# A change to a kernel

A Trainium2 kernel in raw Bass for eight cores. Each change is traced through the code before it is run; then its result is given, and at the end why.

## The inputs

From the reference program:

~~~python
kernel_name = 'mk_recurrent_d1_jaxref_2048_30f04d'
~~~

The reference program's inputs, by name, type and shape, before any split over the cores:

~~~text
L0_attn_x: float32 [8, 2048, 2048]
L0_attn_Wq: float32 [2048, 2048]
L0_attn_Wk: float32 [512, 2048]
L0_attn_Wv: float32 [512, 2048]
L0_attn_Wo: float32 [2048, 2048]
L0_attn_q_norm_w: float32 [128]
L0_attn_k_norm_w: float32 [128]
L0_attn_Wrq: float32 [384, 2048]
L0_attn_Wrk: float32 [384, 2048]
L0_attn_graph_scale: float32 [12]
L0_ffn_gate_w: float32 [5632, 2048]
L0_ffn_up_w: float32 [5632, 2048]
L0_ffn_down_w: float32 [2048, 5632]
L0_ffn_gate_s: float32 [5632]
L0_ffn_up_s: float32 [5632]
L0_ffn_down_s: float32 [2048]
~~~

## The kernel

This version passes the check below. Parts that the changes do not touch are left out, as marked.

~~~python
import numpy as np
import ml_dtypes
from contextlib import ExitStack
import concourse.bass as bass
import concourse.mybir as mybir
from concourse.bass_utils import run_bass_kernel_spmd
F32 = mybir.dt.float32
BF16 = mybir.dt.bfloat16
AF = mybir.ActivationFunctionType
ALU = mybir.AluOpType
AX = mybir.AxisListType
S = 2048
# ... lines 13 to 17 left out
NIC = INTER // 128
# ... lines 19 to 37 left out
NSTEP = NIC
# ... lines 39 to 49 left out
NGO = 4
# ... lines 51 to 113 left out
def build_program():
# ... lines 115 to 145 left out
    with ExitStack() as L0:
# ... lines 147 to 152 left out
        gates_c, ups_c = cf[:, 17:17 + NIC], cf[:, 17 + NIC:17 + 2 * NIC]
        qnw_eff = sbuf("c_qnweff", [128, 1], F32)
        gs_half = sbuf("c_gshalf", [128, 1], F32)
        gsb = sbuf("c_gsb", [128, 12], F32)
        actcst = sbuf("c_actcst", [128, 8], F32)
        lnst = sbuf("st_ln", [128, 4 * 32], F32)
        maxq2 = sbuf("st_maxq2", [128, 64], F32)
        mst = sbuf("st_m", [128, 20], F32)
        mrb = sbuf("st_mrb", [128, 80], F32)
        kv2 = sbuf("st_kv2", [128, 8], F32)
        kvm = sbuf("st_kvm", [128, 4], F32)
        rst = sbuf("st_r", [128, 12], F32)
        rm = sbuf("st_rm", [128, 6], F32)
        rbc = sbuf("st_rbc", [128, 24], F32)
        rb12 = sbuf("st_rb12", [128, 12], F32)
        bneg = sbuf("st_bneg", [128, 64], F32)
        for i, v in enumerate((EPS_LN, EPS_RMS, 1e-30, BMARGIN2)):
            nc.const_aps.register(F32, v, actcst[:, i:i + 1])
        abase = (nc.sbuf_base + 31) // 32 * 32
        arena = sbuf("arena", [128, 204 * KB // 2], BF16)
        at = lambda n, kb, sh, dt: nc.alloc_sbuf_tensor_at(n, sh, dt, offset=abase + kb * KB)
        xn = at("xn", 0, [128, NEC * S], BF16)
        ring = at("ring", 64, [128, NSLOT * PIECE], BF16)
        hfm2 = at("hfm2", 132, [128, 20 * 1024], BF16)
        sg = at("sg", 88, [128, 2 * 1024], F32)
        downs_b = at("downs_b", 88, [128, 2 * 512], F32)
        xs1 = at("xs1", 104, [128, 3 * 4096], BF16)
        xs2 = at("xs2", 176, [128, 2 * 4096], BF16)
        snap = at("snap", 128, [128, 2 * 512], F32)
        snap1 = at("snap1", 172, [128, 512], F32)
        snap2 = at("snap2", 202, [128, 512], F32)
        w52 = [at("w52_0", 192, [128, 2048], BF16), at("w52_1", 96, [128, 2048], BF16)]
        w67 = [at("w67_0", 196, [128, 2048], BF16), at("w67_1", 100, [128, 2048], BF16)]
        w1 = [at("w1_0", 200, [128, 1024], BF16), at("w1_1", 174, [128, 1024], BF16)]
# ... lines 187 to 192 stand in the diff
        bres = [at(f"bres{i}", (76, 104, 108, 112, 116, 120, 124, 176, 180)[i], [128, PIECE], BF16)
                for i in range(9)]
        bstr = at("bstr", 192, [128, NSB * 1024], BF16)
        c21 = at("c21", 202, [128, 512], F32)
        xt = at("xt", 88, [128, 4 * E], F32)
        xnt = at("xnt", 120, [128, 2 * E], BF16)
        vst = [at("vst0", 128, [128, 4 * 512], BF16), at("vst1", 192, [128, 4 * 512], BF16)]
        cosf = at("cosf", 132, [128, S], F32)
        sinf = at("sinf", 140, [128, S], F32)
        usq = at("usq", 148, [128, 2 * 1024], BF16)
        usq2 = at("usq2", 152, [128, 2 * 1024], BF16)
        urs = at("urs", 156, [128, 2 * 1024], F32)
        uln = at("uln", 164, [128, 1024], F32)
        uhat = at("uhat", 168, [128, 2 * 1024], BF16)
        ut1 = at("ut1", 172, [128, 1024], F32)
        ut2 = at("ut2", 200, [128, 1024], F32)
        wvs = at("wvs", 176, [128, 4 * PIECE], BF16)
        uout = at("uout", 192, [128, 4 * 1024], BF16)
        rout = at("rout", 96, [128, 4 * 1024], BF16)
        kvt = at("kvt", 0, [128, 8 * 2048], BF16)
        rkn = at("rkn", 32, [128, 8 * 512], BF16)
        rks = at("rks", 112, [128, 4 * 1024], BF16)
        qg = [at("qg0", 104, [128, 8 * 512], BF16), at("qg1", 96, [128, 8 * 512], BF16)]
        oring = at("oring", 64, [128, NOS * PIECE], BF16)
        rqn = [at("rqn0", 176, [128, 8 * 512], BF16), at("rqn1", 40, [128, 8 * 512], BF16)]
        rqs = [at("rqs0", 120, [128, 4 * 512], BF16), at("rqs1", 48, [128, 4 * 512], BF16)]
        pt = at("pt", 52, [128, 3 * 2048], BF16)
        ob = at("ob", 128, [128, 2 * NH * 512], BF16)
        acc = at("acc", 160, [128, 1024], F32)
        hilo = at("hilo", 200, [128, 2 * 1024], BF16)
        rcp = at("rcp", 164, [128, 2 * 512], F32)
        wtmp = at("wtmp", 168, [128, 2 * 512], F32)
        gws = [at("gw0", 172, [128, 4 * 512], BF16), at("gw1", 124, [128, 4 * 512], BF16)]
        xw = at("xw", 184, [128, NXW * 512], F32)
# ... lines 227 to 233 left out
        with ExitStack() as PC:
            fps = PC.enter_context(nc.psum_tensor("f_ps", [128, 4096], F32))
# ... lines 236 to 252 left out
        rS = [sem(f"rS{i}") for i in range(2)]
        bA = sem("bA"); bO = sem("bO"); bL = sem("bL"); bN = sem("bN"); bD = sem("bD")
        bP = sem("bP"); bB = sem("bB")
        fP = sem("fP"); fA = sem("fA"); fC = sem("fC"); fW = sem("fW"); fX = sem("fX")
        fSi = sem("fSi"); fH = sem("fH"); xnS = sem("xnS"); xnL = sem("xnL")
        fD = sem("fD"); dT = sem("dT"); dV = sem("dV"); gE = sem("gE")
        dA = sem("dA"); dB = sem("dB"); dC = sem("dC"); dO = sem("dO"); wC = sem("wC")
        bresL = [sem(f"bresL_{i}") for i in range(9)]; sL = [sem(f"sL{i}") for i in range(NSB)]
        b11L = [sem(f"b11L{i}") for i in range(NPC)]
        gS = [sem(f"gS{i}") for i in range(NGO)]
        kL = sem("kL"); qL = [sem("qL0"), sem("qL1")]; rL = [sem("rL0"), sem("rL1")]
        eC = sem("eC"); eEx = sem("eEx"); eTr = sem("eTr"); eQ = sem("eQ")
        eSc = sem("eSc"); eRc = sem("eRc"); eNo = sem("eNo")
        eSm = sem("eSm"); eAc = sem("eAc"); eHl = sem("eHl")
        oC = sem("oC"); oL = [sem(f"oL{i}") for i in range(NOS)]; oW = sem("oW"); oT = sem("oT"); oV = sem("oV"); oY = sem("oY")
        wL = [sem(f"wL{i}") for i in range(NXW)]; yS = [sem(f"yS{i}") for i in range(NXW)]
        def ring_ap(i, a, n):
            o = (i % NSLOT) * PIECE + a
            return ring[:, o:o + n]
        def piece_loaded(eng, i):
            skipped = 1 if i >= P_F1 and i % NSLOT in (0, 1) else 0
            eng.wait_ge(ringL[i % NSLOT], 16 * (i // NSLOT + 1 - skipped))
        def piece_source(i):
            if i < P_Q:
                return wk_h, i - P_K
            if i < P_R:
                return wq_h, i - P_Q
            if i < P_F:
                return wr_h, i - P_R
            j = i - (P_F if i < P_F1 else P_F1)
            return (wg_h, wu_h)[j // 2 % 2], j // 4 + NROW * (j % 2)
        def piece_used(eng, i):
            if i < P_F:
                eng.wait_ge(uM, 2 * (i + 1))
            else:
                half = 0 if i < P_F1 else 1
                j = i - (P_F1 if half else P_F)
                eng.wait_ge(fP, 7 * (NSTEP * half + j // 2) + 5)
        def o_slot(i):
            return (i % NOS) * PIECE
        def o_loaded(eng, i):
            eng.wait_ge(oL[i % NOS], 16 * (i // NOS + 1))
        def o_used(eng, i):
            ge, hq = i // 4, i % 4
            if ge >= 12 and ge < 15:
                eng.wait_ge((oT if hq == 3 else oW), (4 if hq == 3 else 12) * ge + 4 * (hq % 3) + 4)
            elif hq == 3:
                eng.wait_ge(oT, 4 * (ge + 1))
            else:
                eng.wait_ge(oW, 3 * (4 * ge + 3) + hq + 1)
        def unit(u):
            if u < NKU:
                return "k", u // 2, u % 2
            if u < NQK:
                return "q", (u - NKU) // 2, u % 2
            return "r", (u - NQK) // 2, u % 2
        def value_slot(t):
            o = t % 4 * 512
            return vst[t % NVS // 4][:, o:o + 512]
        def hidden_home(ic):
            if ic < 8:
                return xn, ic * S + 1024, S
            if ic < NROW:
                return xn, 8 * S + (ic - 8) * 1024, 1024
            j = ic - NROW
            if j < 20:
                return hfm2, j * 1024, 1024
            return xn, 8 * S + (j - 20 + 14) * 1024, 1024
        def hidden(ic, a, n):
            t, o, _ = hidden_home(ic)
            return t[:, o + a:o + a + n]
        def hidden_block(t, i, j):
            h, o, stride = hidden_home(NROW * i + 4 * j)
            return _ap(h, o + 512 * t, [[h.shape[1], 128], [stride, chunks(j)], [1, 512]])
        def b11_home(j):
            h, o, stride = hidden_home(NROW + 4 * j)
# ... lines 329 to 351 left out
                return bres[b22_slot(d, hp // 2)][:, o:o + 512]
            if DOWN[k] == "M2":
                j, cc = hp // 2, hp % 2 * 2 + c
                if d % 2:
                    h, o = b11_home(j)
                    return h[:, o + cc * 1024:o + cc * 1024 + 512]
                return bres[b11_slot(j)][:, cc * 512:(cc + 1) * 512]
            o = down_b(d, k, hp) % 4 * 1024 + c * 512
            return bring[:, o:o + 512]
        def down_bank(d, k, t):
            b = 4 * ((d + k) % 2) + t
            return dps[:, b * 512:(b + 1) * 512]
        def down_pair_used(eng, d, k, hp):
            q = 7 * d + k
            if hp < NHP - 1:
                eng.wait_ge(fD, 10 * q + hp + 1)
            else:
                eng.wait_ge(dT, 4 * (q + 1))
        def b22_loaded(eng, d, j):
            eng.wait_ge(bresL[b22_slot(d, j)], 16 * b22_loads(d))
        def b11_loaded(eng, d, j):
            if d % 2:
                eng.wait_ge(b11L[j], 16 * (d // 2 + 1))
            else:
                eng.wait_ge(bresL[b11_slot(j)], 16 * b11_loads(d, j))
        def stream_loaded(eng, d, k, hp):
            n = down_s(d, k, hp)
            eng.wait_ge(sL[n % NSB], 16 * (n // NSB + 1))
        def c22_tile(t):
            return c22[t // 2][:, t % 2 * 512:(t % 2 + 1) * 512]
        def c11_tile(t):
            return c11[:, t * 512:(t + 1) * 512]
        def keys(kv, j):
            o = (2 * kv + j // 8) * 2048 + j % 8 * 128
            return kvt[:, o:o + 128]
# ... lines 387 to 392 stand in the diff
            half, m = n // NSTEP, n % NSTEP
            i = (P_F, P_F1)[half] + 2 * m
            return i, i + 1
        def step_set(n):
            return n % 2
        def xsum(i):
            return (xs1, xs1, xs1, xs2, xs2)[i][:, (0, 1, 2, 0, 1)[i] * 4096:
                                                ((0, 1, 2, 0, 1)[i] + 1) * 4096]
        def product_weights(n, k, ec):
            pc0, pc1 = step_pieces(n)
            w = step_set(n)
            c = ec * 128
            return {"A11": lambda: ring_ap(pc0, c, 128),
                    "A22": lambda: ring_ap(pc1, 1024 + c, 128),
                    "S1": lambda: w1[w][:, c:c + 128],
                    "S5": lambda: w52[w][:, c:c + 128],
                    "S2": lambda: w52[w][:, 1024 + c:1024 + c + 128],
                    "S6": lambda: w67[w][:, c:c + 128],
                    "S7": lambda: w67[w][:, 1024 + c:1024 + c + 128]}[PRODUCTS[k]]()
        def product_tokens(k, ec):
            name = PRODUCTS[k]
            if name == "S2":
                return xn[:, ec * S:ec * S + 512]
            if name == "S5":
                return xn[:, ec * S + 512:ec * S + 1024]
            i = {"S1": 0, "A11": 1, "A22": 2, "S6": 3, "S7": 4}[name]
            return xsum(i)[:, ec * 512:(ec + 1) * 512]
        def kv_of(h):
            return h // 4
        def load_q(eng, p, half):
            eng.dma_start(
                out=qg[half][:, :],
                in_=_ap(spq_h, (group_of(p) * NH + 8 * half) * 128 * 512,
                        [[512, 128], [128 * 512, 8], [1, 512]]),
            ).then_inc(qL[half], 16)
        def load_rq(eng, p):
            b = p % 2
            g = group_of(p)
            for r in range(4):
                for oc in (1, 2):
                    eng.dma_start(
# ... lines 434 to 437 left out
            for a in range(2):
                for k, src in enumerate((sprq_h, sprks_h)):
                    eng.dma_start(
# ... lines 441 to 443 left out
        with nc.Block("main") as block:
            @block.gpsimd
            def _(gpsimd):
# ... lines 447 to 478 left out
                def load_b22(d, j):
                    half = d // 2
                    if d % 2 == 0 and j == 0:
                        gpsimd.wait_ge(fP, 7 * (NSTEP * half + NSTEP - 1))
                    elif d % 2 == 0:
                        gpsimd.wait_ge(fP, 7 * (NSTEP * half + NSTEP - 1) + (0, 2, 2, 1, 1, 5)[j])
# ... lines 485 to 492 left out
                def load_b11(d, j):
# ... lines 494 to 503 left out
                    else:
                        gpsimd.wait_ge(fP, 7 * NSTEP * (d // 2 + 1))
# ... lines 506 to 509 left out
                def load_stream(d, k):
                    i, h = {"M3": (0, 1), "M7": (1, 0), "M6": (0, 1), "M4": (1, 0)}[DOWN[k]]
                    for hp in range(NHP):
# ... lines 513 to 519 left out
                        else:
                            gpsimd.wait_ge(fP, 7 * (NSTEP * (d // 2) + NSTEP - 1))
# ... lines 522 to 526 left out
                def down_half(half):
                    d = 2 * half
# ... lines 529 to 568 left out
                for i in range(NGO):
                    gpsimd.wait_ge(gS[i], 16 * (64 // NGO))
# ... lines 571 to 578 left out
            def _(sync):
# ... lines 580 to 619 left out
                    elif kind == "q":
                        sync.wait_ge(uO, u + 1)
                        sync.dma_start(
                            out=_ap(spq_h, (2 * hh * NH + oc) * 128 * 512,
                                    [[512, 128], [NH * 128 * 512, 2], [1, 512]]),
                            in_=_ap(uout, (u % 4) * 1024, [[4096, 128], [512, 2], [1, 512]]),
                        ).then_inc(uS[u % 4], 16)
                    else:
                        sync.wait_ge(uH, u + 1)
                        r = u - NQK
                        first = (sprq_h, sprk_h)[oc // 3]
                        sync.dma_start(
                            out=_ap(first, (oc % 3) * 128 * S + hh * 1024, [[S, 128], [1, 1024]]),
                            in_=rout[:, (r % 2) * 2048:(r % 2) * 2048 + 1024],
                        ).then_inc(rS[r % 2], 16)
                        if oc % 3 == 0:
                            second = (sprqu_h, sprks_h)[oc // 3]
                            sync.dma_start(
                                out=_ap(second, hh * 1024, [[S, 128], [1, 1024]]),
                                in_=rout[:, (r % 2) * 2048 + 1024:(r % 2) * 2048 + 2048],
                            ).then_inc(rS[r % 2], 16)
                sync.wait_ge(bA, 1)
                for l in range(4):
                    sync.dma_start(out=_ap(bst_h, l * 6, [[6, 1], [1, 6]]),
                                   in_=rm[32 * l:32 * l + 1, :]).then_inc(bO, 16)
                for l in range(4):
                    sync.dma_start(out=_ap(mst_h, l * 20, [[20, 1], [1, 20]]),
                                   in_=mst[32 * l:32 * l + 1, :]).then_inc(bO, 16)
                sync.wait_ge(bO, 128)
                sync.dma_start(out=mrb[:, :], in_=_ap(mst_h, 0, [[0, 128], [1, 80]])
                               ).then_inc(bL, 16)
                sync.dma_start(out=rbc[:, :], in_=_ap(bst_h, 0, [[0, 128], [1, 24]])
                               ).then_inc(bL, 16)
                def store_g(n):
                    hh, t, e = output_tile(n)
# ... lines 655 to 661 stand in the diff
                        sync.wait_ge(fH, NIC * (d // 2 + 1))
                    else:
                        sync.wait_ge(dO, 16 * d)
                    sync.dma_start(
                        out=downs_b[:, :],
                        in_=_ap(downs_h, d % 2 * 512, [[0, 128], [1024, 2], [1, 512]])
                    ).then_inc(iD, 16)
                def load_x_quadrant(out, t, e):
                    sync.dma_start(
                        out=out,
                        in_=_ap(xnh_h, 8 * e * 1024 + 512 * t,
                                [[NEC * 1024, 128], [1024, 8], [1, 512]]),
                    ).then_inc(xnL, 16)
                def load_relations():
                    for h in range(4):
                        for a in range(2):
                            for k, src in enumerate((sprk_h, sprqu_h)):
                                sync.dma_start(
                                    out=rks[64 * a + 32 * k:64 * a + 32 * k + 32,
                                            h * 1024:(h + 1) * 1024],
                                    in_=_ap(src, 32 * h * S + a * 128,
                                            [[S, 32], [256, 8], [1, 128]]),
                                ).then_inc(kL, 16)
                def load_values():
                    sync.wait_ge(dA, down_a(3, 5, 2) + 1)
                    for h in range(4, NGH):
                        for r in range(4):
                            sync.dma_start(
                                out=rkn[32 * r:32 * r + 32, (h - 4) * 512:(h - 3) * 512],
                                in_=_ap(sprk_h, 32 * h * S + r * 128,
                                        [[S, 32], [512, 4], [1, 128]]),
                            ).then_inc(kL, 16)
                        if h == 7:
                            sync.wait_ge(dA, down_a(3, 5, NPC - 1) + 1)
# ... lines 696 to 706 left out
                sync.wait_ge(fP, 7 * NSTEP)
# ... lines 708 to 752 left out
                for i in range(NGO):
                    sync.wait_ge(gS[i], 16 * (64 // NGO))
# ... lines 755 to 775 left out
            def _(tensor):
# ... lines 777 to 787 left out
                def value(t):
# ... lines 789 to 800 left out
                for t in range(NTT):
                    if t >= VLAG:
                        value(t - VLAG)
                    transposes(t)
                for t in range(NTT - VLAG, NTT):
                    value(t)
# ... lines 807 to 862 left out
                def down_product(d, k):
                    half, q = d // 2, 7 * d + k
                    if DOWN[k] == "M3" and d % 2 == 0:
                        tensor.wait_ge(fH, NIC * (half + 1))
                    for hp in range(NHP):
# ... lines 868 to 874 left out
                        for t in range(4):
                            if hp == 0:
                                if k == 0 and d % 2 == 0:
                                    tensor.wait_ge(fSi, NIC * half + 43 + t // 2)
                                elif k == 0:
                                    tensor.wait_ge(dV, 20 * (d - 1) + 12 + t + 1)
                                elif k == 1 and d % 2 == 0:
                                    tensor.wait_ge(fH, NIC * half + 43 + t // 2)
# ... lines 883 to 898 left out
                for half in range(2):
                    for m in range(NSTEP):
                        n = NSTEP * half + m
                        row, up = n // 2, n % 2
                        for k in range(7):
                            if k == 0:
                                piece_loaded(tensor, step_pieces(n)[0])
                                if m < 2:
                                    tensor.wait_ge(fX, (1, 3)[half])
                                if m >= 2:
                                    tensor.wait_ge((fSi, fH)[up], 2 * row)
                                elif half == 0 and m == 0:
                                    tensor.wait_ge(uH, NUNIT)
                                elif half == 0:
                                    tensor.wait_ge(uX, NPAIR + 12)
                                else:
                                    tensor.wait_ge(dV, 20 + 12 + 4 * up + 4)
                            if k == 1:
                                tensor.wait_ge(fW, 3 * n + 1)
                            if k == 2:
                                tensor.wait_ge(fW, 3 * n + 2)
# ... lines 920 to 925 left out
                            if k == 5:
                                tensor.wait_ge(fW, 3 * n + 3)
# ... lines 928 to 930 left out
                            bank = 4 * up + (2, 0, 3, 1, 2, 0, 3)[k]
                            for ec in range(8):
                                mm = tensor.matmul(
                                    fps[:, bank * 512:(bank + 1) * 512],
# ... lines 935 to 940 left out
                    for d in (2 * half, 2 * half + 1):
# ... lines 942 to 1092 left out
                for e in range(4):
# ... lines 1094 to 1096 left out
                    for hq, t in order:
# ... lines 1098 to 1106 left out
                        bank = 4 * (e % 2) + t
                        project(3, e, t, hq, fin[:, bank * 512:(bank + 1) * 512])
            @block.scalar
            def _(scalar):
                scalar.wait_ge(cst, 1)
                def evac_v(t):
# ... lines 1113 to 1115 left out
                    scalar.copy(value_slot(t), vps[:, (t % 2) * 512:(t % 2 + 1) * 512]).then_inc(vE, 1)
                def evac_t(t):
                    scalar.wait_ge(aT, t + 1)
                    scalar.copy(
# ... lines 1120 to 1143 left out
                    po = (u % 2) * 1024
                    scalar.wait_ge(uM, u + 1)
                    if u >= 2:
                        if u - 2 < NQK:
                            scalar.wait_ge(uSm, u - 1)
                        else:
                            scalar.wait_ge(uNS, NPAIR + u - 1 - NQK)
                    scalar.activation(usq[:, po:po + 1024], ups[:, po:po + 1024],
                                      AF.Square).then_inc(uSq, 1)
                    if kind == "r":
                        continue
                    scalar.wait_ge(uSm, u + 1)
                    scalar.activation(uln[:, :], sps[:, :], AF.Ln, bias=EPS_RMS,
                                      scale=1.0 / 128.0).then_inc(uLn, 1)
                    scalar.drain()
                    if u >= 2:
                        scalar.wait_ge(uH, u - 1)
                    scalar.activation(urs[:, po:po + 1024], uln[:, :], AF.Exp,
                                      scale=-0.5).then_inc(uRs, 1)
                    scalar.wait_ge(uH, u + 1)
                    if u >= 2:
                        scalar.wait_ge(uNS, u // 2)
                    scalar.activation(usq2[:, po:po + 1024], uhat[:, po:po + 1024],
                                      AF.Square).then_inc(uN, 1)
                def bounds():
                    scalar.wait_ge(bD, 1)
                    scalar.activation(maxq2[:, :], maxq2[:, :], AF.Ln, bias=1e-30)
                    scalar.activation(kvm[:, :], kvm[:, :], AF.Ln, bias=1e-30)
                    scalar.wait_ge(bL, 32)
                    scalar.activation(rbc[:, :], rbc[:, :], AF.Ln, bias=1e-30).then_inc(bN, 1)
                    scalar.wait_ge(bP, 1)
                    scalar.activation(maxq2[:, :], maxq2[:, :], AF.Exp, scale=0.5, bias=BMARGIN2)
                    scalar.activation(rb12[:, :], rb12[:, :], AF.Exp, scale=0.5,
                                      bias=BMARGIN2).then_inc(bN, 1)
# ... lines 1178 to 1187 stand in the diff
                def top_gates(d):
                    for t in range(4):
                        gate(16 * d + 12 + t, c11_tile(t))
                def down_copies(d, k):
                    if d % 2 and k == 0:
                        scalar.wait_ge(gE, 16 * d)
                    for t in range(4):
                        scalar.wait_ge(dT, 4 * (7 * d + k) + t + 1)
                        scalar.copy((c11_tile, c22_tile)[k](t), down_bank(d, k, t)).then_inc(dC, 1)
                for half in range(2):
# ... lines 1198 to 1219 stand in the diff
                        if up:
                            continue
                        for a in range(2):
                            ic = row % NROW + NROW * a
                            scalar.wait_ge(fC, 3 * n + a + 2)
                            if row >= 1:
                                scalar.wait_ge(fH, 2 * (row - 1) + a + 1)
                            scalar.activation(
                                sg[:, a * 1024:(a + 1) * 1024],
                                fps[:, 1024 * a:1024 * a + 1024],
                                AF.Silu, scale=gates_c[:, ic:ic + 1]).then_inc(fSi, 1)
                    for d in (2 * half, 2 * half + 1):
                        down_copies(d, 0)
                        if d == 0:
                            bounds()
                        down_copies(d, 1)
                        for t in range(4):
# ... lines 1237 to 1244 stand in the diff
                    p, h = x // 16, x % 16
                    if group_of(p) >= VSUM_G:
                        scalar.wait_ge(eSm, vector_heads_before(p, h) + 1)
                    else:
                        scalar.wait_ge(eQ, quads_before(p, h + 1))
                    if x >= 2:
                        scalar.wait_ge(eNo, x - 1)
                    scalar.activation(rcp[:, so:so + 512], sms[:, :], AF.Ln).then_inc(eSc, 1)
                def inverse_sum(x):
                    so = (x % 2) * 512
                    scalar.drain()
                    scalar.activation(rcp[:, so:so + 512], rcp[:, so:so + 512], AF.Exp,
                                      scale=-1.0).then_inc(eRc, 1)
                scalar.wait_ge(bB, 1)
                k = 0
                last = None
                for p in range(NG):
                    g = group_of(p)
                    for h in range(NH):
                        col = 4 * h + g
                        for i in range(g + 1):
                            for a in range(2):
                                scalar.wait_ge(eC, 2 * k + a + 1)
                                if k >= 3:
                                    scalar.wait_ge(eQ, k - 2)
                                    n = vector_read(k - 3)
                                    if n is not None and a == 0:
                                        scalar.wait_ge(eAc, n + 1)
                                lo, n = 0, 1024
                                if i == g:
                                    lo, n = ((0, 896), (256, 384))[a]
                                scalar.activation(
                                    pt[:, (k % 3) * 2048 + a * 1024:
                                       (k % 3) * 2048 + a * 1024 + n],
# ... lines 1279 to 1289 left out
            def _(vector):
# ... lines 1291 to 1308 left out
                def layer_norm(t):
# ... lines 1310 to 1314 left out
                    vector.tensor_scalar(
                        xnt[:, (t % 2) * E:(t % 2 + 1) * E], xt[:, (t % 4) * E:(t % 4 + 1) * E],
                        lnst[:, o + 24:o + 25], lnst[:, o + 27:o + 28],
                        ALU.subtract, ALU.mult).then_inc(aX, 1)
# ... lines 1319 to 1339 left out
                def first_x_sum(i):
# ... lines 1341 to 1344 left out
                    a, b, op = ((x_part(0, 0), x_part(1, 1), ALU.add),
                                (x_part(1, 0), x_part(1, 1), ALU.subtract),
                                (x_part(0, 1), x_part(0, 0), ALU.subtract),
                                (x_part(0, 0), x_part(1, 0), ALU.add),
                                (x_part(0, 1), x_part(1, 1), ALU.add))[i]
# ... lines 1350 to 1352 left out
                def second_x_sum(i):
                    if i == 0:
                        vector.wait_ge(xnL, 64)
                    a, b, op = ((x_part(0, 0), x_part(1, 0), ALU.add),
                                (x_sum_out(3), x_part(1, 0), ALU.subtract),
                                (x_sum_out(4), x_part(0, 0), ALU.subtract),
                                (x_part(0, 0), x_sum_out(3), ALU.add),
                                (x_sum_out(4), x_part(1, 0), ALU.add))[i]
                    if i >= 3:
                        vector.drain()
                    v = vector.tensor_tensor(x_sum_out(i), a, b, op)
                    if i == 4:
                        v.then_inc(fX, 1)
                def weight_sums(n):
                    pc0, pc1 = step_pieces(n)
                    w = step_set(n)
                    piece_loaded(vector, pc0)
                    piece_loaded(vector, pc1)
                    if n == 1:
                        for i in range(2):
                            vector.wait_ge(rS[i], 16 * 8)
                    if n in (NSTEP, NSTEP + 1):
                        vector.wait_ge(fP, 7 * NSTEP)
                    elif n >= 2:
                        vector.wait_ge(fP, 7 * (n - 1))
                    if n == NSTEP + 1:
                        vector.wait_ge(gE, 32)
                    o0, o1 = (pc0 % NSLOT) * PIECE, (pc1 % NSLOT) * PIECE
                    vector.tensor_tensor(w1[w][:, :], ring[:, o0:o0 + 1024],
                                         ring[:, o1 + 1024:o1 + 2048], ALU.add).then_inc(fW, 1)
                    rows = [[NSLOT * PIECE, 128], [o1 - o0, 2], [1, 1024]]
                    vector.tensor_tensor(
                        _ap(w52[w], 0, [[2048, 128], [1024, 2], [1, 1024]]),
                        _ap(ring, o0, rows), _ap(ring, o0 + 1024, rows),
                        ALU.add).then_inc(fW, 1)
                    vector.tensor_tensor(w67[w][:, :], ring[:, o1:o1 + 2048],
                                         ring[:, o0:o0 + 2048], ALU.subtract).then_inc(fW, 1)
# ... lines 1390 to 1396 stand in the diff
                        vector.drain()
                        vector.scalar_tensor_tensor(
                            hidden(ic, 0, 1024), fps[:, 2048 + 1024 * a:3072 + 1024 * a],
# ... lines 1400 to 1420 stand in the diff
                    vector.wait_ge(fP, 7 * n + 7)
                    vector.tensor_tensor(bank(3), bank(3), snap2[:, :], ALU.add).then_inc(fC, 1)
                    if up:
                        hidden_rows(1)
                vector.wait_ge(csL, 32)
                for u in range(NUNIT):
                    kind, oc, hh = unit(u)
                    po = (u % 2) * 1024
                    if u % 2 == 0 and 2 <= u <= NQK:
                        pair_max(u // 2 - 1)
                    if NQK + 1 <= u < NUNIT - 1:
                        relation_max(u - 1)
                    pv = ups[:, po:po + 1024]
                    if kind == "r":
                        r = u - NQK
                        ro = (r % 2) * 2048
                        vector.wait_ge(uSq, u + 1)
                        if r >= 2:
                            vector.wait_ge(rS[r % 2], 16 * r_stores(r - 2))
                        if oc % 3 == 0:
                            if oc < 3:
                                vector.tensor_copy(rout[:, ro + 1024:ro + 2048], pv)
                            else:
                                vector.tensor_scalar(rout[:, ro + 1024:ro + 2048], pv,
                                                     gs_half[:, 0:1], None, ALU.mult)
                        if oc < 3:
                            gc = gs_half[:, 0:1] if oc == 0 else gs_cols[:, oc:oc + 1]
                            vector.tensor_scalar(rout[:, ro:ro + 1024], pv, gc, None,
                                                 ALU.mult).then_inc(uH, 1)
                        else:
                            vector.tensor_copy(rout[:, ro:ro + 1024], pv).then_inc(uH, 1)
                        if r < 5:
                            first_x_sum(r)
                        continue
# ... lines 1455 to 1474 left out
                    vector.tensor_tensor(uout[:, (u % 4) * 1024:(u % 4 + 1) * 1024],
                                         ut1[:, :], ut2[:, :], ALU.add).then_inc(uO, 1)
# ... lines 1477 to 1500 left out
                def bound_products():
                    vector.wait_ge(bN, 1)
                    vector.tensor_tensor(
                        _ap(maxq2, 0, [[64, 128], [16, 4], [1, 16]]),
                        _ap(maxq2, 0, [[64, 128], [16, 4], [1, 16]]),
                        _ap(kvm, 0, [[4, 128], [1, 4], [0, 16]]), ALU.add)
                    vector.tensor_tensor(
                        _ap(rb12, 0, [[12, 128], [1, 4], [4, 3]]),
                        _ap(rbc, 0, [[24, 128], [6, 4], [1, 3]]),
                        _ap(rbc, 3, [[24, 128], [6, 4], [1, 3]]), ALU.add).then_inc(bP, 1)
                def bounds():
# ... lines 1512 to 1515 left out
                    vector.scalar_tensor_tensor(
# ... lines 1517 to 1519 left out
                        ALU.mult, ALU.subtract).then_inc(bB, 1)
                def a_sum(d, k, j):
                    n = down_a(d, k, j)
                    if d % 2 == 0 and k == 0 and j < 3:
                        vector.wait_ge(fP, 7 * (NSTEP * (d // 2) + NSTEP - 2 + j // 2))
# ... lines 1525 to 1528 left out
                    (t0, i0), (t1, i1), op = {
                        "M5": ((0, 0), (0, 1), ALU.add), "M7": ((0, 1), (1, 1), ALU.subtract),
                        "M1": ((0, 0), (1, 1), ALU.add), "M2": ((1, 0), (1, 1), ALU.add),
                        "M6": ((1, 0), (0, 0), ALU.subtract)}[DOWN[k]]
# ... lines 1533 to 1535 left out
                def b_sum(d, k, hp):
                    n, j = down_b(d, k, hp), hp // 2
                    if d % 2 == 0 and k == 1 and hp < 4:
                        vector.wait_ge(fP, 7 * NSTEP * (d // 2 + 1))
# ... lines 1540 to 1551 left out
                    if DOWN[k] == "M3":
                        v = vector.tensor_tensor(out, stream_rows(d, k, hp, 2), b22_rows(d, hp, 2),
                                                 ALU.subtract)
                    elif DOWN[k] == "M7":
                        v = vector.tensor_tensor(out, stream_rows(d, k, hp, 2), b22_rows(d, hp, 2),
                                                 ALU.add)
                    elif DOWN[k] == "M1":
                        v = vector.tensor_tensor(out, b11_rows(d, hp, 2), b22_rows(d, hp, 2),
                                                 ALU.add)
                    elif DOWN[k] == "M6":
                        v = vector.tensor_tensor(out, b11_rows(d, hp, 2), stream_rows(d, k, hp, 2),
                                                 ALU.add)
                    else:
                        v = vector.tensor_tensor(out, stream_rows(d, k, hp, 2), b11_rows(d, hp, 2),
                                                 ALU.subtract)
                    v.then_inc(dB, 1)
                def down_combine(d, k, t):
                    bank, s5, s3 = down_bank(d, k, t), c11_tile(t), c22_tile(t)
                    lo, hi = downs_b[:, 0:512], downs_b[:, 512:1024]
                    if DOWN[k] == "M3":
                        out = c12[:, t % 2 * 512:(t % 2 + 1) * 512]
                        vector.wait_ge(dC, 8 * d + 4 + t + 1)
                        if t >= 2:
                            vector.wait_ge(gE, 16 * d + t - 1)
                        if t == 0:
                            vector.wait_ge(iD, 16 * (d + 1))
                        vector.tensor_tensor(out, s3, s5, ALU.add)
# ... lines 1579 to 1585 left out
                    if DOWN[k] == "M7":
                        vector.tensor_tensor(s5, bank, s5, ALU.subtract).then_inc(dV, 1)
                    elif DOWN[k] == "M1":
                        vector.tensor_tensor(s5, bank, s5, ALU.add)
                        vector.tensor_tensor(s3, bank, s3, ALU.add).then_inc(dV, 1)
                    elif DOWN[k] == "M6":
                        vector.tensor_tensor(s3, bank, s3, ALU.add).then_inc(dV, 1)
                        vector.tensor_tensor(s5, s5, lo, ALU.mult)
                    elif DOWN[k] == "M2":
                        vector.tensor_tensor(s3, s3, bank, ALU.subtract)
                        vector.drain()
                        vector.tensor_tensor(s3, s3, hi, ALU.mult).then_inc(dO, 1)
                    else:
                        vector.tensor_tensor(c21[:, :], bank, lo, ALU.mult).then_inc(dV, 1)
                        vector.drain()
                        vector.tensor_tensor(s3, c21[:, :], s3, ALU.add).then_inc(dO, 1)
                        vector.tensor_tensor(s5, c21[:, :], s5, ALU.add).then_inc(dO, 1)
                def keep_m2(d, t):
                    vector.wait_ge(gE, 16 * d + 4 + t + 1)
# ... lines 1605 to 1628 left out
                for half in range(2):
                    for m in range(NSTEP):
                        if m + 1 < NSTEP:
                            weight_sums(NSTEP * half + m + 1)
                        else:
                            a_sum(2 * half, 0, 0)
                            a_sum(2 * half, 0, 1)
                        combine(NSTEP * half + m)
                    down_step(2 * half)
                    down_step(2 * half + 1)
                    if half == 0:
                        weight_sums(NSTEP)
                    for t in range(4):
                        down_combine(2 * half + 1, 6, t)
                def add_quad(k, i):
                    po = (k % 3) * 2048
                    if i == 0:
                        vector.wait_ge(eEx, 2 * k + 2)
                        vector.drain()
                        vector.tensor_tensor(acc[:, :], pt[:, po:po + 1024],
                                             pt[:, po + 1024:po + 2048],
                                             ALU.add).then_inc(eAc, 1)
                        return
                    for a in range(2):
                        vector.wait_ge(eEx, 2 * k + a + 1)
                        vector.drain()
                        v = vector.tensor_tensor(
                            acc[:, :], acc[:, :],
                            pt[:, po + a * 1024:po + (a + 1) * 1024], ALU.add)
                    v.then_inc(eAc, 1)
                def split_sum(p, h):
# ... lines 1660 to 1663 left out
                    vector.tensor_tensor(acc[:, 0:512], acc[:, 0:512], acc[:, 512:1024], ALU.add)
# ... lines 1665 to 1669 left out
                    vector.tensor_tensor(hilo[:, ho + 512:ho + 1024], acc[:, 0:512],
                                         hilo[:, ho:ho + 512], ALU.subtract).then_inc(eHl, 1)
                def normalise(x):
# ... lines 1673 to 1676 left out
                    if x == 0:
                        vector.wait_ge(gE, 64)
# ... lines 1679 to 1682 left out
                def output(i, acc):
# ... lines 1684 to 1690 left out
                    vector.tensor_tensor(
                        xw[:, s * 512:(s + 1) * 512],
                        wtmp[:, (i % 2) * 512:(i % 2 + 1) * 512],
                        xw[:, s * 512:(s + 1) * 512], ALU.add).then_inc(oY, 1)
# ... lines 1695 to 1722 left out
                for n in range(48, 64):
                    bank = 4 * (n // 4 % 2) + n % 4
                    output(n, fin[:, bank * 512:(bank + 1) * 512])
# ... lines 1726 to 1779 left out
~~~

## The check

Each version is built for the chip and then run in the instruction-level simulator with its race detector on. The run must end, and the outputs must be finite and agree with the reference within bounds. A version can fail by a data race, a semaphore race, a deadlock, NaN or inf, wrong values, a read of memory that it has not written, or a refusal by the build. The simulator fills memory that was never written with NaN and refuses most reads of bytes that still belong to an earlier tile. The race detector takes semaphore waits and drains, with what follows from them, as order. Queue order serves between TensorE's matmuls and transposes, except in the row-tile case below; on another engine it does not order a compute instruction's write after an earlier compute instruction's read, whatever the distance. It also counts as data races, when nothing orders them, two engines on one PSUM bank and 32-partition quadrant, reads included; two matmuls from different row tiles of one tiling mode into one bank and quadrant; and two Pool instructions in which different Q7 cores both read or both write the same 16 partitions, the cores being counted from each operand's start partition. A wait on an engine's compute instruction covers its earlier compute instructions. Most reads of SBUF or PSUM bytes last written under another tensor's name are refused, padding included.

## Change 1, to the kernel above

~~~diff
--- before.py
+++ after.py
@@ -187,6 +187,9 @@
         aring = at("aring", 64, [128, 3 * 2048], BF16)
         bring = at("bring", 80, [128, 4 * 1024], BF16)
         gout = at("gout", 92, [128, NGO * 512], BF16)
+        gtop = {1: at("gtop1", 164, [128, 4 * 512], BF16), 3: at("gtop3", 188, [128, 4 * 512], BF16)}
+        snap_in = at("snap_in", 156, [128, 2 * 512], F32)
+        snap1_in = at("snap1_in", 160, [128, 512], F32)
         c11 = at("c11", 96, [128, 4 * 512], F32)
         c22 = [at("c22_0", 128, [128, 2 * 512], F32), at("c22_1", 172, [128, 2 * 512], F32)]
         c12 = at("c12", 184, [128, 2 * 512], F32)
@@ -387,6 +390,13 @@
         def values(kv, j):
             o = j // 2 * 2048 + 1024 + j % 2 * 512 + kv * 128
             return kvt[:, o:o + 128]
+        def gate_home(n):
+            d, r = n // 16, n % 16
+            if d % 2 and r >= 12:
+                return gtop[d][:, (r - 12) * 512:(r - 11) * 512]
+            return gout[:, n % NGO * 512:(n % NGO + 1) * 512]
+        def snaps(n):
+            return (snap_in, snap1_in) if n == NSTEP else (snap, snap1)
         def gate_slot(s):
             return gws[s // 4][:, s % 4 * 512:(s % 4 + 1) * 512]
         def step_pieces(n):
@@ -655,7 +665,7 @@
                     sync.wait_ge(gE, n + 1)
                     sync.dma_start(
                         out=_ap(spg_h, (hh * 8 + t) * 128 * E + e * 512, [[E, 128], [1, 512]]),
-                        in_=gout[:, (n % NGO) * 512:(n % NGO + 1) * 512],
+                        in_=gate_home(n),
                     ).then_inc(gS[n % NGO], 16)
                 def load_downs(d):
                     if d % 2 == 0:
@@ -1178,10 +1188,9 @@
                 def gate(n, value):
                     d, r = n // 16, n % 16
                     scalar.wait_ge(dO, n + 1 if r < 8 else 16 * d + 9 + r % 4 * 2 + r // 12)
-                    if n >= NGO:
+                    if n >= NGO and not (d % 2 and r >= 12):
                         scalar.wait_ge(gS[n % NGO], 16 * (n // NGO))
-                    scalar.activation(gout[:, (n % NGO) * 512:(n % NGO + 1) * 512],
-                                      value, AF.Silu).then_inc(gE, 1)
+                    scalar.activation(gate_home(n), value, AF.Silu).then_inc(gE, 1)
                 def left_gates(d):
                     for t in range(4):
                         gate(16 * d + 8 + t, c22_tile(t))
@@ -1198,22 +1207,22 @@
                     for m in range(NSTEP):
                         n = NSTEP * half + m
                         row, up = n // 2, n % 2
-                        if half == 1 and m == 0:
-                            scalar.wait_ge(gE, 28)
+                        mid, low = snaps(n)
                         scalar.wait_ge(fP, 7 * n + 1)
                         if n >= 1:
                             scalar.wait_ge(fC, 3 * n - 2)
-                        scalar.copy(snap[:, 0:512], fps[:, 2048 * up + 1024:2048 * up + 1536]
+                        scalar.copy(mid[:, 0:512], fps[:, 2048 * up + 1024:2048 * up + 1536]
                                     ).then_inc(fA, 1)
                         scalar.wait_ge(fP, 7 * n + 2)
                         if n >= 1:
                             scalar.wait_ge(fC, 3 * n - 1)
-                        scalar.copy(snap1[:, :], fps[:, 2048 * up:2048 * up + 512]
+                        scalar.copy(low[:, :], fps[:, 2048 * up:2048 * up + 512]
                                     ).then_inc(fA, 1)
                         scalar.wait_ge(fP, 7 * n + 3)
-                        scalar.copy(snap[:, 512:1024], fps[:, 2048 * up + 1536:2048 * up + 2048]
+                        scalar.copy(mid[:, 512:1024], fps[:, 2048 * up + 1536:2048 * up + 2048]
                                     ).then_inc(fA, 1)
                         if half == 1 and m == 0:
+                            left_gates(1)
                             top_gates(1)
                             for i in range(NGO):
                                 scalar.wait_ge(gS[i], 16 * (32 // NGO))
@@ -1237,8 +1246,8 @@
                             gate(16 * d + t, c12[:, t % 2 * 512:(t % 2 + 1) * 512])
                         for t in range(4):
                             gate(16 * d + 4 + t, c22_tile(t))
-                        left_gates(d)
                         if d != 1:
+                            left_gates(d)
                             top_gates(d)
                 def log_sum(x):
                     so = (x % 2) * 512
@@ -1390,7 +1399,8 @@
                 def combine(n):
                     row, up = n // 2, n % 2
                     bank = lambda b: fps[:, 2048 * up + b * 512:2048 * up + (b + 1) * 512]
-                    p1, q1 = snap[:, 0:512], snap[:, 512:1024]
+                    mid, low = snaps(n)
+                    p1, q1 = mid[:, 0:512], mid[:, 512:1024]
                     def hidden_rows(a):
                         ic = row % NROW + NROW * a
                         vector.wait_ge(fSi, 2 * row + a + 1)
@@ -1400,21 +1410,21 @@
                             ups_c[:, ic:ic + 1], sg[:, a * 1024:(a + 1) * 1024],
                             ALU.mult, ALU.mult).then_inc(fH, 1)
                     vector.wait_ge(fA, 3 * n + 2)
-                    vector.tensor_tensor(snap2[:, :], snap1[:, :], p1, ALU.add)
+                    vector.tensor_tensor(snap2[:, :], low[:, :], p1, ALU.add)
                     vector.wait_ge(fA, 3 * n + 3)
                     vector.drain()
                     vector.tensor_tensor(snap2[:, :], snap2[:, :], q1, ALU.subtract)
                     vector.wait_ge(fP, 7 * n + 4)
-                    vector.tensor_tensor(snap1[:, :], snap1[:, :], bank(1), ALU.subtract)
+                    vector.tensor_tensor(low[:, :], low[:, :], bank(1), ALU.subtract)
                     vector.wait_ge(fP, 7 * n + 5)
                     vector.drain()
-                    vector.tensor_tensor(snap1[:, :], snap1[:, :], bank(2), ALU.add)
+                    vector.tensor_tensor(low[:, :], low[:, :], bank(2), ALU.add)
                     vector.drain()
                     vector.tensor_tensor(fps[:, 2048 * up + 512:2048 * up + 1536],
                                          fps[:, 2048 * up + 512:2048 * up + 1536],
-                                         snap[:, :], ALU.add).then_inc(fC, 1)
+                                         mid[:, :], ALU.add).then_inc(fC, 1)
                     vector.wait_ge(fP, 7 * n + 6)
-                    vector.tensor_tensor(bank(0), snap1[:, :], bank(0),
+                    vector.tensor_tensor(bank(0), low[:, :], bank(0),
                                          ALU.subtract).then_inc(fC, 1)
                     if up:
                         hidden_rows(0)
~~~

### Trace

1. Hunks in order.
 - New SBUF names: gtop1 at 164 KB (4 KB), gtop3 at 188 KB (4 KB), snap_in at 156 KB (4 KB), snap1_in at 160 KB (2 KB).
 - New helpers: `gate_home(n)` picks gtop for odd d and r >= 12, otherwise gout; `snaps(n)` picks the new snapshots for n == NSTEP only.
 - `store_g`: the source becomes `gate_home(n)`.
 - `gate`: no gS wait for odd d, r >= 12; the output becomes `gate_home(n)`.
 - Scalar half loop: `wait_ge(gE, 28)` goes, the copies use mid/low, and `left_gates(1)` moves behind the third copy of step NSTEP.
 - Scalar down loop: `left_gates(d)` runs only for d != 1.
 - `combine`: snap and snap1 become mid and low.

2. Constants. `NIC * half + 43 + t // 2` and `(j - 20 + 14)` fit NIC = NSTEP = 44 and NROW = 22. The entry step of half 1 is n = 44, up = 0, on banks 0..3. The fP values are 309 after product 0 and 311 after product 2.

3. Who else owns 156..168 KB? `hfm2` covers 132..172 KB, 2 KB per row. So snap_in and snap1_in lie on rows j = 12, 13, 14, and gtop1 on j = 16, 17. Could half 0's down products still be reading those rows? The first scalar copy waits `fP, 7 * n + 1` = 309. TensorE issues that product after every product of d = 0 and d = 1, and the Trainium skill's TensorE page says matmuls start and complete in program order. The vector sums over hidden and over B11 (whose odd-d home is also hidden space) feed those matmuls, so they come earlier by dA/dB. The B11 loads were awaited by their readers. The write is ordered.

4. Do half 1's hidden writes hit live snapshots? Row 12 on a = 1 is written in the combine of n = 69, and rows 16 and 17 at n = 77 and 79. The reads of snap_in are in combine(44) on the vector engine, with `vector.drain()` in `hidden_rows` and fP/fA/fSi waits between. gtop1 is read by the stores of gates 28..31. Scalar waits every `gS[i]` >= 16*8 = 128 after `top_gates(1)`, and its later fSi is awaited by `hidden_rows`. The rows are rewritten whole, 1024 wide, under hfm2's name before half 1 reads them.

5. Does dropping `wait_ge(gE, 28)` uncover c22? The old snap at 128 and snap1 at 172 share bytes with c22_0 and c22_1, which the left gates read. Step 44 now writes 156..162 KB instead. Step 45 returns to snap and snap1, but scalar has by then done left_gates(1), top_gates(1) and the gS waits of 128. The stores behind those waited gE up to 32, so scalar's own reads are finished. The vector writes to c22 came before through dO.

6. Does something else on the vector engine lean on gE 28? `snap2` at 202 KB is also `c21`. combine(44) writes snap2 after the last M4 sum read c21 (dO 32). In front of combine(44) stands weight_sums(45), with `if n == NSTEP + 1: vector.wait_ge(gE, 32)`. Gate 31 waits dO for 16+9+6+1 = 32. That covers the c21 read, and also c11 under w52_1/w67_1 (96..104) and c22_1 under w1_1 (174).

7. Is there a cycle? Gates 24..31 now need fP 311, while vector needs gE 32 before weight_sums(45). Products 0..2 of step 44 need `fX` 3, dV 20+12+4 = 36, and fW 133 and 134. weight_sums(44) gives the fW and precedes `down_combine(1, 6, t)`; dV 36 is product 5 of d = 1, whose combine lies in down_step. The copies wait fC 130, 131 at most, which combine(43) gave. So fP 311 is reached without gates 24..31. The dO values 25..32 come from down_combine(1, 6, t), which needs only dT and the earlier copies. Then gE 32, weight_sums(45) and combine(44) follow.

8. Could a hidden sync or gpsimd wait put a needed load behind store 24? The old gate 24 needed dO 25, itself after weight_sums(44) on vector. So step 44's pieces, and any x quadrants read in down_step, could not have stood behind it even then. Pieces of step 45 are not needed to reach gE 32. The sync lines themselves are left out. Two other printed gE waits, `16 * d + 4 + t + 1` = 21..24 in keep_m2 and `16 * d + t - 1` in M3, come from gates 16..23, which stay before the step.

9. Semaphore counts. Gate 28 no longer waits gS[0] >= 112, so stores 24 and 28 may both be in flight on gS[0]. The DMA page of the Trainium skill warns that two DMAs sharing a semaphore can meet a partial wait early. Is there a wait at 112? Only gate(28) had it. The next wait is 128, eight stores of 16, which takes all of both. In d = 3 the next is 16*16 = 256, again all. Gate 24 waits 96, which only stores 0..20 can supply, since store 24 waits gE 25.

10. Values and order of gates. The gE order stays 24..27 then 28..31, and `store_g` waits n+1, so each store reads its own tile. gate_home gives 512 columns in both arms, and no gtop slot is used twice. In-place arithmetic on low keeps the old drains; `mid[:, :]` is 1024 F32 as snap was. These are SBUF operands on scalar, vector and DMA, which is legal.

11. PSUM. Scalar reads banks 2, 0, 3 of the low group while vector's M4 combine uses 4*((1+6)%2) = 4..7. The banks are disjoint. fP orders matmul before copy, and banks 0..3 were freed by dV 36.

12. gtop3 at 188..192 KB. c12 ends at 188, bres ends at 184, and bstr starts at 192. xs2 (176..192) was read by half 1's products, which finished before d = 3's gates. xw (from 184) also covers it in the output phase; both printed `gS` loops wait 256 on sync and gpsimd before that phase. The xw load lines are left out, so that order is not fully visible.

13. Weighing. No certain fault appears on the printed lines. The riskiest new access is the early snapshot and gtop1 on hfm2 bytes, closed by fP 309 on the way in and gS 128 plus fSi on the way out. The remaining doubt is the xw load against gtop3 and the hidden sync order. The forecast is a pass.

Verdict before the run: it passes the check (chance of passing: 82 in 100).

### Result

The version failed with a data race.

~~~text
RaceCondition: Single-core race (core 0)
WRITE(ring_44) without proper synchronization with prior op READ(ring_44) which is DVE instruction #1120, but this WRITE is only synchronized with DVE instructions through #1119. The current op is SDMA packets on SWDGE queue 0 (qPoolDynamic) engines 0,1,2,3,4,5,6,7,8,9,10,11,12,13,14,15 (#296 on engine 0).
Prior Instruction I-23121 : DVE TensorTensor out=[dt.bfloat16@w67_0_55_set:[[2048, 128], [1, 2048]]] in=[dt.bfloat16@ring_44_set+6144:[[12288, 128], [1, 2048]], dt.bfloat16@ring_44_set+4096:[[12288, 128], [1, 2048]]] op=AluOpType.subtract  update:S[fW]++1
Current Instruction I-652 :  PL DMACopy out=[dt.bfloat16@ring_44_set+4096:[[12288, 128], [1, 2048]]] in=[dt.float32@wu_set+262144:[[2048, 128], [1, 2048]]] queue=qPoolDynamic mode=Copy oob_is_err=True cce_op=AluOpType.bypass single_packet=False ant_dge_precooked=False  update:S[ringL2]+=16
~~~

## Trying a fix

The current op loads piece P_F1+6 into ring slot 2 (offset 4096). Its prior read, DVE #1120, is the third sum of `weight_sums(44)`, w67_0 from slots 2 and 3. `piece_used` waits only `fP` 7*44+5 = 313, products 0 to 4, while TensorE waits `fW` 135 at product 5. At product 2 it waits `fW` 134, hence "through #1119". In steps other than a half's first a snapshot's wait on `fC` 3n-2 likely reaches product 4 through `fA`, and the sums of n precede that `combine`. At the half's entry `fC` 130 comes before `weight_sums(44)`. The deleted `wait_ge(gE, 28)` carried the order through dO 31. A repair must order each reload after the third sum. Waiting `fW` 3n+3 in `piece_used` does so for both pieces and leaves the early snapshots alone.

~~~diff
--- before.py
+++ after.py
@@ -292,4 +292,5 @@
                 j = i - (P_F1 if half else P_F)
                 eng.wait_ge(fP, 7 * (NSTEP * half + j // 2) + 5)
+                eng.wait_ge(fW, 3 * (NSTEP * half + j // 2) + 3)
         def o_slot(i):
             return (i % NOS) * PIECE
~~~

For piece P_F1 the count is 3*44+3 = 135, exactly DVE #1120, and slot 3 gets the same wait. Later `fW` increments come from the same engine after the counted ones. The sums need their own pieces, not the load that reuses the slot, so no cycle appears. No space or count total changes. A second order lost with `gE` 28, in a left-out load or in the gtop3 bytes, remains the main risk. Chance of passing: 84 in 100.

The patched version passed the check.

The pass confirms that the third sum's order was all the check still missed; the patched version was not run on a chip. It cures the fault and keeps the whole change. The try says "The deleted `wait_ge(gE, 28)` carried the order"; `left_gates(1)`, then ahead of the copies, already waited `dO` 25 to 31 on scalar, so its move opened the gap. That product 4 waits on `fA` was a marked guess; the lines that would show it are left out. At other steps the new wait is likely redundant.

## Why change 1 failed

The rule comes from the check: a DMA write into a ring slot must be ordered after every vector read of it. Before the change scalar ran `left_gates(1)` ahead of the copies, and gate 24 needs `dO` 25, given after `weight_sums(44)`. On a chip nothing orders the pair either, but the 2048-wide sum follows directly while three products of eight matmuls pass; harm is unclear (not run).

The trace in hindsight. No step visited `piece_used`. Step 5 asked only whether dropping `wait_ge(gE, 28)` uncovers c22, and did not ask what else the moved `left_gates(1)` had held back. Step 6 asked the vector side, and step 8 asked only whether a load could come too late, never too early.

Step 7 even held the needed facts: `weight_sums(44)` precedes `down_combine(1, 6, t)`, gates 24..31 are off the path, and the copies need no more than `fC` 130 and 131. It used them only against a cycle. No step asked whether a DMA refill of the ring had hung on gate 24's `dO` wait.

The printed lines `eng.wait_ge(fP, 7 * (NSTEP * half + j // 2) + 5)` and `if k == 5: tensor.wait_ge(fW, 3 * n + 3)`, read side by side, would have raised the question. Step 13's doubts, the xw load and the hidden sync order, gave no failure in the patched version.

To carry over. When a wait is removed or work moved behind an engine's copies, follow what those copies release in turn, down to DMA refills. Check that each refill's wait covers, itself or through a chain of other waits, every reader of the slot, also at the first step of a half, where the usual chain through the previous combine is broken.
